# A change to a kernel

A Trainium2 kernel in raw Bass. Each change is traced through the code before it is run; then its result is given, and at the end why.

## The inputs

From the reference program:

~~~python
kernel_name = 'mk_conv_preact_d2_conv_nhwc512_r4_a4fb91'
~~~

The reference program's inputs, by name, type and shape:

~~~text
x: float32 [8, 56, 56, 128]
L0_conv_W_u: float32 [256, 128]
L0_conv_b_u: float32 [256]
L0_conv_W_v: float32 [256, 128]
L0_conv_b_v: float32 [256]
L0_conv_W_o: float32 [128, 256]
L0_conv_b_o: float32 [128]
L0_conv_rpe_in_w: float32 [128, 2]
L0_conv_rpe_in_b: float32 [128]
L0_conv_rpe_h_w: float32 [3, 128, 128]
L0_conv_rpe_h_b: float32 [3, 128]
L0_conv_rpe_out_w: float32 [256, 128]
L0_conv_rpe_out_b: float32 [256]
L1_conv_Wq: float32 [128, 128]
L1_conv_Wk: float32 [128, 128]
L1_conv_Wv: float32 [128, 128]
L1_conv_conv_w: float32 [128, 128, 1, 1]
L1_conv_proj_w: float32 [128, 128]
L1_conv_proj_b: float32 [128]
~~~

## The kernel

This version passes the check below. Parts that the changes do not touch are left out, as marked.

~~~python
from contextlib import ExitStack
import concourse.bass as bass
from concourse import mybir
BATCH, SIDE, CH = 8, 56, 128
TOK = SIDE * SIDE
EXP = 2 * CH
GROUP_CH = 4
TAPS = 2 * SIDE - 1
NFFT = 2 * SIDE
NF = NFFT // 2 + 1
HEADS, HD = 8, 16
TT = 112
TPC = 4
COLS = TT * TPC
NCH = TOK // COLS
RC = 4 * TAPS
NRC = TAPS * NFFT // RC
CC = 8
NCC = EXP // CC
PADW = 64
HK = 96
QKM = 2 * HD + 1
QKW = QKM + 1
# ... lines 24 to 27 left out
def bcast(ap, axis, n):
    shape = list(ap.shape)
    shape.insert(axis, n)
    return ap.unsqueeze(axis).to_broadcast(shape)
# ... lines 32 to 35 left out
def scratch(nc, t):
    def dram(name, shape):
        return nc.dram_tensor(name, shape, F32, kind="Internal").ap()
    t.XR = dram("x_rms", (BATCH, CH, TOK))
    t.V = dram("conv_in", (BATCH, SIDE, EXP, PADW))
    t.S = dram("shortcut", (BATCH, CH, TOK))
    t.G = dram("taps", (EXP, TAPS, NFFT))
    t.Y = dram("conv_out", (BATCH, EXP, TOK))
    t.X1 = dram("x_mid", (BATCH, CH, TOK))
    t.XN = dram("x_mid_normed", (BATCH, CH, TOK))
    t.VT = dram("v_heads", (BATCH * TOK, HD * HEADS))
    t.QK = dram("qk_heads", (BATCH * TOK, HEADS, QKW))
WEIGHT_TILES = 15
WU, WV, WO, RH, RO, WQ, WK, WVV, PW = 0, 2, 4, 6, 9, 11, 12, 13, 14
def load_weights(nc, t, k):
    with ExitStack() as ctx:
        raw = ctx.enter_context(nc.sbuf_tensor("w_raw", [128, WEIGHT_TILES, 128], F32))
        ps = [ctx.enter_context(nc.psum_tensor(f"w_ps{n}", [128, 512], F32)) for n in range(4)]
# ... lines 54 to 59 left out
        rows = [
            (WU, 2, t.L0_conv_W_u.rearrange("(a p) c -> p a c", p=128)),
            (WV, 2, t.L0_conv_W_v.rearrange("(a p) c -> p a c", p=128)),
            (WO, 2, t.L0_conv_W_o.rearrange("p (a c) -> p a c", a=2)),
            (RH, 3, t.L0_conv_rpe_h_w.rearrange("a p c -> p a c")),
            (RO, 2, t.L0_conv_rpe_out_w.rearrange("(a p) c -> p a c", p=128)),
            (WQ, 1, t.L1_conv_Wq), (WK, 1, t.L1_conv_Wk), (WVV, 1, t.L1_conv_Wv),
            (PW, 1, t.L1_conv_proj_w),
        ]
        biases = [
            (0, 2, t.L0_conv_b_u.rearrange("(a p) -> p a", p=128)),
            (2, 2, t.L0_conv_b_v.rearrange("(a p) -> p a", p=128)),
            (4, 1, t.L0_conv_b_o.rearrange("(a p) -> p a", p=128)),
            (5, 3, t.L0_conv_rpe_h_b.rearrange("a p -> p a")),
            (8, 2, t.L0_conv_rpe_out_b.rearrange("(a p) -> p a", p=128)),
        ]
        consts_in = [(k.ident[:], t.c_ident), (k.avg[:], t.c_avg), (k.fwd_h[:], t.c_fwd_h),
                     (k.fwd_w[:], t.c_fwd_w), (k.tap_p[:], t.c_tap_p), (k.tap_q[:], t.c_tap_q),
# ... lines 78 to 84 stand in the diff
                dst = raw[:, at:at + n, :] if n > 1 else raw[:, at, :]
                sp.dma_start(dst, src).then_inc(loaded, 16)
        @block.scalar
        def _(act):
            for at, n, src in biases:
                act.dma_start(k.bias[:, at:at + n], src, allow_slow_non_contiguous=True).then_inc(consts, 16)
            for dst, src in consts_in:
                act.dma_start(dst, src, allow_slow_non_contiguous=True).then_inc(consts, 16)
            act.wait_ge(consts, 16 * (len(biases) + len(consts_in)))
            act.wait_ge(loaded, 16 * len(rows))
        @block.vector
        def _(dve):
            dve.memset(k.ones[:], 1.0).then_inc(filled, 1)
            dve.wait_ge(filled, 1)
            for n in range(4):
                lo, hi = 4 * n, min(4 * n + 4, WEIGHT_TILES)
                dve.wait_ge(turned, n + 1)
                if n < 3:
                    dve.tensor_copy(k.w[:, lo:hi, :], ps[n][:, 0:128 * (hi - lo)].rearrange("p (a c) -> p a c", c=128)).then_inc(copied, 1)
            dve.tensor_copy(k.w[:, WK, :], ps[3][:, 0:128]).then_inc(copied, 1)
            dve.tensor_scalar(k.w[:, WVV, :].rearrange("p (d h) -> p d h", h=HEADS), ps[3][:, 128:256].rearrange("p (h d) -> p d h", h=HEADS),
                              2.0, None, ALU.mult).then_inc(copied, 1)
            dve.tensor_copy(k.w[:, PW, :], ps[3][:, 256:384]).then_inc(copied, 1)
            dve.wait_ge(copied, 6)
        @block.tensor
        def _(pe):
            pe.wait_ge(loaded, 16 * len(rows))
            pe.wait_ge(consts, 16 * (len(biases) + len(consts_in)))
            for n in range(4):
                lo, hi = 4 * n, min(4 * n + 4, WEIGHT_TILES)
                for m in range(lo, hi):
                    last = pe.transpose(ps[n][:, 128 * (m - lo):128 * (m - lo) + 128], raw[:, m, :], k.ident[:])
                last.then_inc(turned, 1)
class GroupStats:
    def __init__(self, ctx, nc, name):
        def sb(n, shape):
            return ctx.enter_context(nc.sbuf_tensor(f"{name}_{n}", shape, F32))
        def sem(n):
            return ctx.enter_context(nc.semaphore(f"{name}_{n}"))
# ... lines 124 to 132 left out
        self.ps = ctx.enter_context(nc.psum_tensor(f"{name}_ps", [128, 512], F32))
# ... lines 134 to 137 left out
    def on_vector(self, dve, b):
# ... lines 139 to 146 left out
        dve.tensor_tensor(self.dev2[:], self.dev[:], self.dev[:], ALU.mult).then_inc(self.s_dev2, 1)
        dve.wait_ge(self.s_dev_ps, b + 1)
        dve.tensor_tensor(self.var[:], self.ps[:, 2:3], self.gm[:, 1:2], ALU.add).then_inc(self.s_var, 1)
        dve.wait_ge(self.s_var, b + 1)
        dve.tensor_scalar(self.var[:], self.var[:], 1e-5, None, ALU.add).then_inc(self.s_var_eps, 1)
# ... lines 152 to 154 left out
        dve.tensor_scalar(self.shift[:], self.gm[:, 0:1], self.scale[:, 0:1], -1.0, ALU.mult, ALU.mult).then_inc(self.s_shift, 1)
# ... lines 156 to 164 left out
def project_in(nc, t, k):
    with ExitStack() as ctx:
        def sb(n, shape):
            return ctx.enter_context(nc.sbuf_tensor(n, shape, F32))
        def psum(n):
            return ctx.enter_context(nc.psum_tensor(n, [128, 512], F32))
        def sem(n):
            return ctx.enter_context(nc.semaphore(n))
        x_in = [sb(f"x_in{n}", [TT, NCH * TPC, CH]) for n in range(2)]
        xT, xg, xr, short = ([sb(f"{n}{m}", [128, TOK]) for m in range(2)] for n in ("xT", "xg", "xr", "short"))
# ... lines 175 to 179 left out
        ps_ss = psum("ps_sumsq")
        ps_t, ps_bc, ps_v = ([psum(f"{n}{m}") for m in range(2)] for n in ("ps_turn", "ps_bcast", "ps_v"))
# ... lines 182 to 201 left out
        def _(sp):
            with sp.Fori(0, BATCH // 2) as i:
                for a in range(2):
                    b = i * 2 + a
                    sp.wait_ge(x_turned, b * NCH + NCH)
                    src = t.x_rows[bass.ds(b * TOK, TOK), :]
# ... lines 208 to 213 left out
        def _(pe):
            pe.sem_inc(x_turned, 2 * NCH)
            pe.sem_inc(ss_ready, 2)
            def body(b, a, turn, norm, project):
                if turn:
                    pe.wait_ge(x_loaded[a], (b + 2 - a) * 8 + 16)
                for c in range(NCH + 1):
                    if c < NCH and project:
                        pe.wait_ge(rinv_ready, b + 1)
                        for m in range(TPC):
                            last = pe.transpose(ps_bc[c % 2][:, m * TT:(m + 1) * TT], rinv[:, c * TPC + m:c * TPC + m + 1].to_broadcast([TT, 128]),
                                                k.ident[0:TT, 0:TT])
                        last.then_inc(bc_ready, 1)
                    if c < NCH and turn:
                        pe.wait_ge(x_copied, (b + 2) * NCH + c + 1)
                        for m in range(TPC):
                            last = pe.transpose(ps_t[(a * NCH + c) % 2][:, m * TT:(m + 1) * TT], x_in[a][:, c * TPC + m, :], k.ident[0:TT, 0:TT])
                        last.then_inc(x_turned, 1)
                    if c and norm:
                        pe.wait_ge(sq_ready, (b + 1) * NCH + c)
                        for m in range(TPC):
                            last = pe.matmul(ps_ss[0:TT, (c - 1) * TPC + m:(c - 1) * TPC + m + 1], sq[(c - 1) % 2][:, m * TT:(m + 1) * TT], k.ones[:, 0:1],
                                             start=True, stop=True)
                        last.then_inc(ss_ready, 1)
# ... lines 238 to 246 left out
        def _(act):
# ... lines 248 to 254 left out
            def body(b, a, turn, norm, project):
# ... lines 256 to 262 left out
                def store(c):
                    n = (a * NCH + c) % 2
                    act.wait_ge(v_ready, (b * NCH + c) * 2 + 4)
                    for h in range(2):
                        dst = t.V[bass.ds(b, 1), c * ROWS:(c + 1) * ROWS, h * 128:(h + 1) * 128, :]
                        act.dma_start(dst.rearrange("b r c w -> c (b r) w"), v_sb[n][:, h]).then_inc(v_stored[n], 16)
                if turn:
                    act.wait_ge(copies_read, b + 3)
                for c in range(NCH + 2):
                    if c > 1 and project:
                        silu(c - 2)
                    if c < NCH and turn:
                        act.wait_ge(x_turned, (b + 4) * NCH + c + 1)
                        act.activation(xT[a][:, cols(c)], ps_t[(a * NCH + c) % 2][:, 0:COLS], ACT.Copy).then_inc(x_copied, 1)
# ... lines 277 to 280 left out
                    if c > 1 and project:
                        store(c - 2)
                if turn:
                    gs.on_scalar(act, b + 2)
                if norm:
                    act.wait_ge(ss_ready, (b + 2) * NCH + 2)
                    act.activation(rt[:], ps_ss[0:TT, 0:NCH * TPC], ACT.Sqrt, scale=1.0 / CH).then_inc(rt_ready, 1)
# ... lines 288 to 298 left out
        def _(dve):
            dve.sem_inc(copies_read, 2)
            dve.sem_inc(xr_ready, 1)
            def body(b, a, turn, norm, project):
# ... lines 303 to 308 left out
                for c in range(NCH + 1):
                    if c and project:
                        dve.wait_ge(bc_ready, b * NCH + c)
                        dve.tensor_tensor(xr[a][:, cols(c - 1)], xg[a][:, cols(c - 1)], ps_bc[(c - 1) % 2][:, 0:COLS], ALU.mult).then_inc(xr_ready, 1)
                    if c < NCH and norm:
                        dve.tensor_scalar(xg[1 - a][:, cols(c)], xT[1 - a][:, cols(c)], gs.scale[:, 0:1], gs.shift[:, 0:1], ALU.mult, ALU.add)\
# ... lines 315 to 318 left out
                    if c < NCH and norm:
                        dve.wait_ge(xg_ready, (b + 1) * NCH + c + 1)
                        dve.scalar_tensor_tensor(out=short[1 - a][:, cols(c)], in0=xT[1 - a][:, cols(c)], scalar=k.bias[:, 4:5],
                                                 in1=xg[1 - a][:, cols(c)], op0=ALU.add, op1=ALU.add).then_inc(short_ready, 1)
# ... lines 323 to 327 left out
                if norm:
                    dve.wait_ge(rt_ready, b + 2)
                    dve.tensor_scalar(rt_eps[:], rt[:], 1e-8, None, ALU.add).then_inc(eps_ready, 1)
# ... lines 331 to 334 left out
def make_taps(nc, t, k):
    with ExitStack() as ctx:
        def sb(n, shape):
            return ctx.enter_context(nc.sbuf_tensor(n, shape, F32))
        def psum(n):
            return ctx.enter_context(nc.psum_tensor(n, [128, 512], F32))
        def sem(n):
            return ctx.enter_context(nc.semaphore(n))
        W = 4
        STEPS = NRC // W
        ROUNDS = 4
        LAST = (ROUNDS - 1) * STEPS
# ... lines 347 to 349 left out
        hb = sb("rpe_h_b4", [128, ROUNDS - 1, 128])
# ... lines 351 to 354 left out
        ps_t = [psum(f"ps_pos{n}") for n in range(5)]
        ps_ss = psum("ps_pos_ss")
        ps_bc = [psum(f"ps_pos_bc{n}") for n in range(2)]
# ... lines 358 to 383 left out
        def _(pe):
            def linear(i, m):
# ... lines 386 to 389 left out
                if r == 0:
                    rows = slice(32 * m, 32 * m + 3)
                    pe.matmul(ps_t[j % 5][:, 0:RC], rpe4[rows, :], coords[rows, s, :], start=True, stop=True).then_inc(lin, 1)
                else:
                    if m == 0 and s == 0:
                        pe.wait_ge(relu, i * W)
                    pe.matmul(ps_t[j % 5][:, 0:RC], k.w[:, RH + r - 1, :], acts[:, at_cols(s * W + m)], start=True, stop=False)
# ... lines 397 to 402 left out
            def sums(i):
# ... lines 404 to 406 left out
                for m in range(W):
                    last = pe.matmul(ps_ss[32 * m:32 * m + 32, 0:RC], k.ones[:, 0:32], sq[i % 2 * W + m][:], start=True, stop=True)
                last.then_inc(ss, 1)
# ... lines 410 to 418 left out
            for i in range(ROUNDS * STEPS + 3):
                steps = i < ROUNDS * STEPS
                if steps:
                    linear(i, 0)
                if 0 <= i - 2 < ROUNDS * STEPS:
# ... lines 424 to 435 left out
            for at in range(NRC):
                pe.wait_ge(act_r, at + 1)
                for h in range(2):
                    if at >= 2:
                        pe.wait_ge(g_hi if h else g_lo, at - 1)
                    else:
                        pe.wait_ge(relu, ROUNDS * NRC)
                    pe.matmul(ps_t[2 * (at % 2) + h][:, 0:RC], k.w[:, RO + h, :], acts[:, at_cols(at)], start=True, stop=True).then_inc(g_ps, 1)
        @block.scalar
        def _(act):
# ... lines 446 to 454 left out
            def root(i):
# ... lines 456 to 458 left out
                act.activation(rt[i % 2][:], ps_ss[:, 0:RC], ACT.Sqrt, scale=1.0 / CH).then_inc(rt_s, 1)
            for i in range(ROUNDS * STEPS + 2):
                if i >= 2:
                    root(i - 2)
                if i < ROUNDS * STEPS:
# ... lines 464 to 470 left out
        def _(dve):
# ... lines 472 to 478 left out
            def update(i):
                s = i % STEPS
                dve.wait_ge(rt_s, i + 1)
                if i < STEPS:
                    dve.tensor_scalar(norm[:, s, :], rt[i % 2][:], 1e-8, None, ALU.add).then_inc(n_r, 1)
                else:
                    dve.wait_ge(n_r, i - STEPS + 1)
                    dve.scalar_tensor_tensor(out=norm[:, s, :], in0=norm[:, s, :], scalar=1e-8, in1=rt[i % 2][:], op0=ALU.mult, op1=ALU.add).then_inc(n_r, 1)
# ... lines 487 to 491 left out
            def normalize(i):
                for m in range(W):
# ... lines 494 to 496 left out
                    dve.tensor_tensor(acts[:, at_cols(at)], acts[:, at_cols(at)], ps_bc[at % 2][:, 0:RC], ALU.mult).then_inc(act_r, 1)
            for i in range(ROUNDS * STEPS + 3):
                if 0 <= i - 2 < ROUNDS * STEPS:
# ... lines 500 to 502 left out
                if i < ROUNDS * STEPS:
                    rectify(i)
            for at in range(NRC):
# ... lines 506 to 508 left out
                dve.tensor_scalar(taps[at % 4][:, 1, :], ps_t[2 * (at % 2) + 1][:, 0:RC], k.bias[:, 9:10], None, ALU.add).then_inc(g_hi, 1)
def convolve(nc, t, k):
    PC = CC * NF
    with ExitStack() as ctx:
        def sb(n, shape):
            return ctx.enter_context(nc.sbuf_tensor(n, shape, F32))
        def psum(n):
            return ctx.enter_context(nc.psum_tensor(n, [128, 512], F32))
        def sem(n):
            return ctx.enter_context(nc.semaphore(n))
# ... lines 519 to 527 left out
        ps_g, ps_x, ps_q, ps_y = psum("ps_g"), psum("ps_x"), psum("ps_q"), psum("ps_y")
        ps_z = [[psum(f"ps_z{m}{n}") for n in range(2)] for m in range(2)]
# ... lines 530 to 565 left out
        def _(pe):
            pe.sem_inc(x_ps, 2)
            def taps(c, part):
# ... lines 569 to 572 left out
                if part < 2:
                    for x in range(4):
                        last = pe.matmul(ps_g[0:TAPS, x * 2 * NF:(x + 1) * 2 * NF], g_in[:, 4 * part + x, :], k.tap_p[:], start=True, stop=True)
                else:
                    for ri in range(2):
                        last = pe.matmul(ps_g[0:NFFT, 0:PC], k.tap_q[:, 2 * (part - 2) + ri, :],
                                         g_half[:, ri].rearrange("p c f -> p (c f)"), start=(ri == 0), stop=(ri == 1))
                last.then_inc(g_ps, 1)
            def image_h(n, b):
                pe.wait_ge(v_loaded[b % 2], (n - b) * 8 + (b // 2 + 1) * 16)
                pe.wait_ge(x_half_r, n + 1)
                for c in range(CC // 2):
                    last = pe.matmul(ps_x[0:120, c * 2 * NF:(c + 1) * 2 * NF], v_in[b % 2][:, c * 2 * PADW:c * 2 * PADW + 120], k.fwd_h[:],
                                     start=True, stop=True)
                last.then_inc(x_ps, 1)
            def image_w(n, b):
                pe.wait_ge(x_half_r, n + 2)
                pe.wait_ge(terms_r, n + 1)
                for x in range(2):
                    last = pe.matmul(ps_z[b % 2][x][0:NFFT, 0:PC], k.fwd_w[:, x, :], x_half[b % 2][:].rearrange("p c a f -> p (c a f)"), start=True, stop=True)
                last.then_inc(z_ps, 1)
            def back_w(n, b):
                pe.wait_ge(prod_r, n * 2 + 4)
                for c in range(CC // 2):
                    for x in range(2):
                        last = pe.matmul(ps_q[0:2 * NF, c * NFFT:(c + 1) * NFFT], prod[b % 2][:, x, c * 2 * NF:(c + 1) * 2 * NF],
                                         k.inv_w[:, x, :], start=(x == 0), stop=(x == 1))
                last.then_inc(q_ps, 1)
            def back_h(n):
                pe.wait_ge(q_r, n + 1)
                pe.wait_ge(y_r, n + 1)
                for x in range(2):
                    last = pe.matmul(ps_y[0:2 * SIDE, 0:CC // 2 * SIDE], k.inv_h[:, x, :], q_half[:, :, x, :],
                                     start=(x == 0), stop=(x == 1))
                last.then_inc(y_ps, 1)
# ... lines 608 to 627 left out
        def _(act):
# ... lines 629 to 631 left out
            def copy_x(n, b):
                act.wait_ge(x_ps, n + 3)
                for a, lo in ((0, 0), (1, 64)):
                    for x, to in ((0, 0), (1, 64)):
                        src = ps_x[lo:lo + SIDE, 0:PC].rearrange("p (c x f) -> p c x f", x=2, f=NF)[:, :, x]
                        last = act.activation(x_half[b % 2][to:to + SIDE, :, a], src, ACT.Copy)
                last.then_inc(x_half_r, 1)
            def copy_taps(c, a, part):
                act.wait_ge(g_ps, c * 4 + part + 1)
                if part < 2:
                    act.activation(g_half[:, :, 4 * part:4 * part + 4, :].rearrange("p r c f -> p c r f"),
                                   ps_g[0:TAPS, 0:PC].rearrange("p (c r f) -> p c r f", r=2, f=NF), ACT.Copy).then_inc(g_read, 1)
                else:
                    act.wait_ge(spec_read, c + 1)
                    act.activation(spec[a % 2][:, part - 2, :], ps_g[0:NFFT, 0:PC], ACT.Copy).then_inc(g_read, 1)
            def store(c, b):
                act.wait_ge(y_r, c * BATCH + b + 2)
                dst = t.Y[b, bass.ds(c * CC, CC), :].rearrange("(c a) (h w) -> a h c w", a=2, w=SIDE)
                for x in range(2):
                    act.dma_start(dst[x], y_sb[b % 2][x * SIDE:(x + 1) * SIDE]).then_inc(y_stored[b % 2], 16)
# ... lines 652 to 656 left out
            def body(c, a):
                for b in range(BATCH):
                    n = c * BATCH + b
                    act.wait_ge(q_ps, n + 1)
                    act.activation(q_half[:].rearrange("p c r w -> p (c r w)"), ps_q[0:2 * NF, 0:CC // 2 * NFFT], ACT.Copy).then_inc(q_r, 1)
# ... lines 662 to 665 left out
                    if b:
                        store(c, b - 1)
                store(c, BATCH - 1)
# ... lines 669 to 672 left out
        def _(dve):
# ... lines 674 to 677 left out
            def multiply(n, b, a):
                dve.wait_ge(z_ps, n + 1)
                dve.wait_ge(prod_r, n * 2 + 2)
                for x, s, z in ((0, 0, 0), (1, 1, 1), (2, 0, 1), (3, 1, 0)):
                    last = dve.tensor_tensor(terms[:, x, :], spec[a][:, s, :], ps_z[b % 2][z][0:NFFT, 0:PC], ALU.mult)
                last.then_inc(terms_r, 1)
                dve.wait_ge(terms_r, n + 3)
                dve.tensor_tensor(prod[b % 2][:, 0, :], terms[:, 0, :], terms[:, 1, :], ALU.subtract).then_inc(prod_r, 1)
                dve.tensor_tensor(prod[b % 2][:, 1, :], terms[:, 2, :], terms[:, 3, :], ALU.add).then_inc(prod_r, 1)
# ... lines 687 to 703 left out
def project_out(nc, t, k):
    with ExitStack() as ctx:
        def sb(n, shape):
            return ctx.enter_context(nc.sbuf_tensor(n, shape, F32))
        def psum(n):
            return ctx.enter_context(nc.psum_tensor(n, [128, 512], F32))
        def sem(n):
            return ctx.enter_context(nc.semaphore(n))
        PARTS = ((0, 3), (3, NCH))
        xr = [sb(f"xr_in{n}", [128, TOK]) for n in range(2)]
        y = [sb(f"y{n}", [128, 2, TOK]) for n in range(2)]
        s = [sb(f"s{n}", [128, TOK]) for n in range(2)]
        u = [sb(f"u{n}", [128, 2, COLS]) for n in range(2)]
        z = [sb(f"z{n}", [128, 2, COLS]) for n in range(2)]
        x1 = [sb(f"x1_{n}", [128, TOK]) for n in range(2)]
        xn = sb("xn1", [128, TOK])
        gs = GroupStats(ctx, nc, "gn1")
        ps_u = [psum(f"ps_u{n}") for n in range(4)]
        ps = [psum(f"ps_wo{n}") for n in range(2)]
        loaded = [sem(f"chunk_loaded{n}") for n in range(2 * len(PARTS))]
        u_ps, u_ready, z_ready, o_ps, x1_ready, xn_ready = (sem(n) for n in ("u_ps", "u_ready", "z_ready", "wo_ps", "x1_ready", "xn_ready"))
# ... lines 725 to 739 left out
        def _(sp):
            def load(b, a):
                for x, (lo, hi) in enumerate(PARTS):
                    at, part = slice(lo * COLS, hi * COLS), loaded[a * len(PARTS) + x]
# ... lines 744 to 747 left out
            def store(b, a):
                sp.wait_ge(x1_ready, b * NCH + 3 * NCH)
                sp.dma_start(t.X1[bass.ds(b, 1)].rearrange("b p t -> (b p) t"), x1[a][:]).then_inc(x1_stored[a], 16)
                sp.wait_ge(xn_ready, b * 4 + 12)
                sp.dma_start(t.XN[bass.ds(b, 1)].rearrange("b p t -> (b p) t"), xn[:]).then_inc(xn_stored, 16)
            for a in range(2):
                load(a, a)
            with sp.Fori(1, BATCH // 2) as i:
                for a in range(2):
                    load(i * 2 + a, a)
                    store(i * 2 + a - 2, a)
            for a in range(2):
                store(BATCH - 2 + a, a)
        @block.tensor
        def _(pe):
            def gate(b, at):
                n, m = b * NCH + at, at % 2
                for x, (lo, hi) in enumerate(PARTS):
                    if at % NCH == lo:
# ... lines 767 to 770 left out
            def body(b, a):
                for c in range(NCH):
# ... lines 773 to 775 left out
                    for h in range(2):
                        last = pe.matmul(ps[m][:, 0:COLS], k.w[:, WO + h, :], z[m][:, h, :], start=(h == 0), stop=(h == 1))
                    last.then_inc(o_ps, 1)
# ... lines 779 to 785 left out
        def _(dve):
            dve.sem_inc(x1_ready, 2 * NCH)
            dve.sem_inc(z_ready, 2)
            def gated(b, at):
                n = b * NCH + at
                dve.wait_ge(u_ready, n * 2 + 6)
                dve.tensor_tensor(z[at % 2][:], u[at % 2][:], y[at // NCH % 2][:, :, cols(at % NCH)], ALU.mult).then_inc(z_ready, 1)
            def body(b, a):
                dve.wait_ge(x1_stored[a], (b - a) * 8 + 16)
                dve.wait_ge(xn_ready, b * 4 + 4)
                for c in range(NCH):
# ... lines 797 to 799 left out
                    dve.wait_ge(o_ps, n + 1)
                    dve.tensor_tensor(x1[a][:, cols(c)], s[a][:, cols(c)], ps[m][:, 0:COLS], ALU.add).then_inc(x1_ready, 1)
                    dve.wait_ge(x1_ready, n + 2 * NCH + 1)
                    dve.bn_stats(gs.parts[:, c, :], x1[a][:, cols(c)]).then_inc(gs.s_parts, 1)
# ... lines 804 to 808 left out
        def _(pool):
            def body(b, a):
# ... lines 811 to 813 left out
                for m in range(4):
                    at = slice(m * TOK // 4, (m + 1) * TOK // 4)
                    pool.tensor_scalar(xn[:, at], x1[a][:, at], gs.scale[:, 0:1], gs.shift[:, 0:1], ALU.mult, ALU.add).then_inc(xn_ready, 1)
# ... lines 817 to 830 left out
            def body(b, a):
                for c in range(NCH):
                    if inside(b * NCH + c + 2):
                        silu(b - a, a * NCH + c + 2)
                gs.on_scalar(act, b)
            silu(0, 0)
            silu(0, 1)
            images(act, body)
            for m in range(2):
                act.wait_ge(x1_stored[m], 16 * (BATCH // 2 + 1))
            act.wait_ge(xn_stored, 16 * (BATCH + 1))
def attend(nc, t, k):
    TB, BPB, GB, GU = 112, 4, 28, 14
    NB = BATCH * TOK // (TB * BPB)
    NU = 2 * NB
    UPI = NU // BATCH
# ... lines 847 to 853 stand in the diff
        def psum(n, shape=(128, 512)):
            return ctx.enter_context(nc.psum_tensor(n, list(shape), F32))
        def sem(n):
            return ctx.enter_context(nc.semaphore(n))
        xn = [sb(f"xn_in{m}", [128, BPB * TB]) for m in range(3)]
        qkv = [sb(f"qkv{m}", [TB, BPB, 3 * CH]) for m in range(2)]
        sq = [sb(f"sq{m}", [TB, 2, 3 * CH]) for m in range(2)]
        nsq, nsc, nrm, rn = ([sb(f"{n}{m}", [TB, BPB, 24]) for m in range(2)] for n in ("nsq", "nsq_c", "nrm", "rnorm"))
        st_v = [sb(f"st_v{m}", [TB, BPB, CH]) for m in range(2)]
        st_qk = [sb(f"st_qk{m}", [TB, BPB, HEADS, QKW]) for m in range(2)]
        vb = [sb(f"v_blocks{m}", [128, GB, 2, 64]) for m in range(NIN)]
        kb = [sb(f"k_blocks{m}", [128, GU, HD, 4]) for m in range(2)]
        qk = [sb(f"qk_rows{m}", [128, GB + 1, QKW]) for m in range(NIN)]
        ex = [sb(f"s_exp{m}", [128, GU, 64]) for m in range(2)]
        eb = [sb(f"e_blocks{m}", [128, GU, 64]) for m in range(2)]
        dsq, wgt = ([sb(f"{n}{m}", [128, GU, 1]) for m in range(2)] for n in ("d_sq", "d_sq_inv"))
        qm = [sb(f"q_mixed{m}", [128, GU + 3, HD]) for m in range(2)]
        km = [sb(f"k_mixed{m}", [128, GU, HD]) for m in range(2)]
# ... lines 872 to 899 stand in the diff
        def _(sp):
            def load_xn(n):
                if n >= 3:
                    sp.wait_ge(qkv_ps, (n - 2) * BPB)
                b, c = n // NCH, n % NCH
                sp.dma_start(xn[n % 3][:], t.XN[b, :, c * BPB * TB:(c + 1) * BPB * TB]).then_inc(xn_loaded[n % 3], 16)
            def turn(n):
                at = slice(n * BPB * TB, (n + 1) * BPB * TB)
                m = n % NIN
                if n < NIN:
                    sp.wait_ge(cleared, m + 1)
                else:
                    sp.wait_ge(o_r, 2 * (n - NIN) + 2)
                sp.wait_ge(st_stored[n % 2], 32 * (n // 2 + 1))
                v = t.VT[at].rearrange("(g r a q) (d h) -> a q d g r h", q=4, r=2, a=2, h=HEADS)
                for a in range(2):
# ... lines 916 to 918 left out
                sp.dma_start(qk[m][:, 0:GB, :], t.QK[at].rearrange("(g n) h x -> (n h) g x", n=16)).then_inc(in_loaded[m], 16)
            for n in range(3):
                load_xn(n)
            for n in range(NB):
                if n + 3 < NB:
# ... lines 924 to 926 left out
        def _(pool):
            for m in range(NIN):
                pool.memset(qk[m][:, GB:, :], 0.0)
                pool.memset(vb[m][:], 0.0).then_inc(cleared, 1)
            for i in range(NU):
# ... lines 932 to 934 left out
                pool.tensor_tensor(kb[i % 2][:], bcast(km[i % 2][:], 3, 4), bcast(bcast(k.same4[:], 1, HD), 1, GU), ALU.mult).then_inc(k_r, 1)
        @block.tensor
        def _(pe):
            def project(bk):
                n, j = bk // BPB, bk % BPB
                if j == 0:
                    pe.wait_ge(xn_loaded[n % 3], 16 * (n // 3 + 1))
                if bk >= 2:
                    pe.wait_ge(qkv_read, bk - 1)
                pe.matmul((ps_f if bk % 2 else ps_a)[0:TB, 0:3 * CH], xn[n % 3][:, j * TB:(j + 1) * TB], k.w[:, WQ:WQ + 3, :].rearrange("p a c -> p (a c)"),
                          start=True, stop=True).then_inc(qkv_ps, 1)
            def groups(i):
                return [(g, i % 2 * GU + g) for g in range(GU)]
            def scores(i):
                n = i // 2
                if i % 2 == 0:
# ... lines 951 to 956 stand in the diff
                        to = ps_s[64 * a:64 * a + 64, g // 7, g % 7 * 64:g % 7 * 64 + 64]
                        last = pe.matmul(to, v[:, gb, a, :], v[:, gb, a, :], start=True, stop=True)
                last.then_inc(s_ps, 1)
            def mix(i):
                n = i // 2
                pe.wait_ge(e_r, i + 1)
                if i:
                    pe.wait_ge(q_r, i)
                    pe.wait_ge(km_r, i)
                for g, gb in groups(i):
                    for a in range(2):
                        rows = slice(64 * a, 64 * a + 64)
                        last = pe.matmul(ps_m[rows, g * QKM:g * QKM + 64], eb[i % 2][rows, g, :], strided(qk[n % NIN][rows], gb * QKW, [[1, 64]]), start=True, stop=True)
                last.then_inc(m_ps, 1)
            def logits(i):
                pe.wait_ge(q_r, i + 1)
                pe.wait_ge(k_r, i + 1)
                if i:
                    pe.wait_ge(l_exp, i)
                for g in range(GU):
                    for s in range(4):
                        rows, half = slice(32 * s, 32 * s + 32), 64 * (s % 2)
                        last = pe.matmul(ps_l[half:half + 64, s // 2, g * HD:g * HD + 64], kb[i % 2][rows, g].rearrange("p d m -> p (d m)"), qm[i % 2][rows, g:g + 4, :],
                                         start=True, stop=True)
                last.then_inc(l_ps, 1)
# ... lines 982 to 1007 stand in the diff
            for i in range(ROUNDS):
                bk = AHEAD * BPB + 2 * i
                if unit(i + 1):
                    scores(i + 1)
                if unit(i - 2):
                    outputs(i - 2)
                if unit(i):
# ... lines 1015 to 1027 stand in the diff
            def copy_in(bk):
                n, j = bk // BPB, bk % BPB
                act.wait_ge(qkv_ps, bk + 1)
                if bk >= 4:
                    act.wait_ge(nsq_r, bk // 2 - 1)
                if j == 0 and n >= 2:
                    act.wait_ge(st_r, n - 1)
                to, ps = sq[bk // 2 % 2][:, j % 2], (ps_f if bk % 2 else ps_a)[0:TB, 0:3 * CH]
                act.activation(to[:, 0:2 * CH], ps[:, 0:2 * CH], ACT.Square)
                act.activation(to[:, 2 * CH:].rearrange("p (h d) -> p d h", h=HEADS), ps[:, 2 * CH:].rearrange("p (d h) -> p d h", h=HEADS), ACT.Square)
                act.activation(qkv[n % 2][:, j, :], ps, ACT.Copy).then_inc(qkv_read, 1)
            def root(n):
                act.wait_ge(nsc_r, n + 1)
                act.activation(nrm[n % 2][:], nsc[n % 2][:], ACT.Sqrt).then_inc(nrm_r, 1)
            def store_heads(n):
                at = slice(n * BPB * TB, (n + 1) * BPB * TB)
                act.wait_ge(st_r, n + 1)
                act.dma_start(t.VT[at].rearrange("(j p) x -> p j x", p=TB), st_v[n % 2][:]).then_inc(st_stored[n % 2], 16)
                act.dma_start(t.QK[at].rearrange("(j p) h x -> p j (h x)", p=TB), st_qk[n % 2][:].rearrange("p j h x -> p j (h x)")).then_inc(st_stored[n % 2], 16)
            def exp_s(i):
                act.wait_ge(s_ps, i + 1)
                if i >= 2:
                    act.wait_ge(e_r, i - 1)
                act.activation(ex[i % 2][:].rearrange("p (j g) x -> p j (g x)", j=2), ps_s[:, :, 0:GU // 2 * 64], ACT.Exp).then_inc(s_exp, 1)
            def exp_l(i):
                act.wait_ge(l_ps, i + 1)
                if i >= 2:
                    act.wait_ge(p_r, i - 1)
                act.activation(pe_[i % 2][:].rearrange("p r g e -> p r (g e)"), ps_l[:, :, 0:GU * HD], ACT.Exp).then_inc(l_exp, 1)
            def leave_mix(i):
                ps = ps_m[:, 0:GU * QKM].rearrange("p (g x) -> p g x", x=QKM)
                act.wait_ge(m_ps, i + 1)
                if i >= 2:
                    act.wait_ge(q_r, i - 1)
# ... lines 1062 to 1075 stand in the diff
                    if bk // BPB + 1 < AHEAD:
                        root(bk // BPB)
                    if bk // BPB:
                        store_heads(bk // BPB - 1)
            exp_s(0)
            for i in range(ROUNDS + 1):
                bk = AHEAD * BPB + 2 * i
                if i % 2 == 0 and i // 2 + AHEAD - 1 < NB:
                    root(i // 2 + AHEAD - 1)
                if unit(i + 1):
                    exp_s(i + 1)
                if i % 2 == 1 and i // 2 + AHEAD - 1 < NB:
                    store_heads(i // 2 + AHEAD - 1)
                if unit(i):
# ... lines 1090 to 1102 stand in the diff
                n, a = pr // 2, pr % 2
                dve.wait_ge(qkv_read, pr * 2 + 2)
                dve.tensor_reduce(nsq[n % 2][:, 2 * a:2 * a + 2, :], sq[pr % 2][:].rearrange("p j (h d) -> p j h d", d=HD), AX, ALU.add).then_inc(nsq_r, 1)
            def clamp(n):
                dve.wait_ge(nsq_r, 2 * n + 2)
                dve.tensor_scalar(nsc[n % 2][:], nsq[n % 2][:], 1e-24, None, ALU.max).then_inc(nsc_r, 1)
            def normalize(n):
                a = n % 2
                dve.wait_ge(nrm_r, n + 1)
                dve.reciprocal(rn[a][:], nrm[a][:]).then_inc(rn_r, 1)
                if n >= 2:
                    dve.wait_ge(st_stored[a], 32 * (n // 2))
                dve.tensor_copy(st_qk[a][:, :, :, QKM], nrm[a][:, :, 16:24])
                dve.wait_ge(rn_r, n + 1)
                for x, at in ((0, 0), (1, HD + 1)):
                    dve.tensor_tensor(st_qk[a][:, :, :, at:at + HD], qkv[a][:, :, x * CH:(x + 1) * CH].rearrange("p j (h d) -> p j h d", d=HD),
                                      bcast(rn[a][:, :, 8 * x:8 * x + 8], 3, HD), ALU.mult)
                dve.tensor_tensor(st_v[a][:].rearrange("p j (d h) -> p j d h", h=HEADS), qkv[a][:, :, 2 * CH:].rearrange("p j (d h) -> p j d h", h=HEADS),
                                  bcast(rn[a][:, :, 16:24], 2, HD), ALU.mult).then_inc(st_r, 1)
            def mask(i):
                dve.wait_ge(s_exp, i + 1)
                if i >= 2:
                    dve.wait_ge(m_ps, i - 1)
                dve.tensor_tensor(eb[i % 2][:], ex[i % 2][:], bcast(k.same8[:], 1, GU), ALU.mult).then_inc(e_r, 1)
            def weigh(i):
                a = i % 2
                ps = ps_m[:, 0:GU * QKM].rearrange("p (g x) -> p g x", x=QKM)
                dve.wait_ge(d_r, i + 1)
                dve.reciprocal(wgt[a][:], dsq[a][:]).then_inc(w_r, 1)
                dve.wait_ge(w_r, i + 1)
                dve.wait_ge(km_r, i + 1)
                if i >= 2:
                    dve.wait_ge(l_ps, i - 1)
                dve.tensor_tensor(qm[a][:, 0:GU, :], ps[:, :, 0:HD], wgt[a][:].to_broadcast([128, GU, HD]), ALU.mult).then_inc(q_r, 1)
            def divide(i):
                a = i % 2
                dve.wait_ge(l_exp, i + 1)
                dve.tensor_reduce(zs[a][:], pe_[a][:], AX, ALU.add).then_inc(z_r, 1)
                dve.wait_ge(z_r, i + 1)
                dve.reciprocal(zi[a][:], zs[a][:]).then_inc(zi_r, 1)
                dve.wait_ge(zi_r, i + 1)
                if i >= 2:
# ... lines 1145 to 1163 stand in the diff
                dve.memset(st_qk[m][:, :, :, HD:HD + 1], 1.0)
            for pr in range(AHEAD * 2):
                squares(pr)
                if pr % 2:
                    clamp(pr // 2)
                    if pr // 2:
                        normalize(pr // 2 - 1)
            mask(0)
            for i in range(ROUNDS):
                if unit(i + 1):
                    mask(i + 1)
                if unit(i - 2):
                    leave(i - 2)
                if unit(i):
# ... lines 1178 to 1185 stand in the diff
                    if pr % 2:
                        clamp(pr // 2)
                if i % 2 == 0 and i // 2 + AHEAD - 1 < NB:
                    normalize(i // 2 + AHEAD - 1)
def build(nc, t):
    scratch(nc, t)
    with ExitStack() as ctx:
        k = Net()
        def sb(n, shape):
            return ctx.enter_context(nc.sbuf_tensor(n, shape, F32))
        k.w = sb("weights", [128, WEIGHT_TILES, 128])
# ... lines 1197 to 1203 stand in the diff
        k.inv_w, k.inv_h = sb("inv_w", [NFFT, 2, NFFT]), sb("inv_h", [2 * NF, 2, 2 * SIDE])
        load_weights(nc, t, k)
        project_in(nc, t, k)
        make_taps(nc, t, k)
        convolve(nc, t, k)
        project_out(nc, t, k)
        attend(nc, t, k)
def tables():
    import numpy as np
    two_pi = 2.0 * np.pi / NFFT
    f, g, m = np.arange(NF), np.arange(NFFT), np.arange(SIDE)
    taps = np.arange(TAPS) - (SIDE - 1)
    c = {}
    c["c_ident"] = np.eye(128)
    c["c_avg"] = np.kron(np.eye(128 // GROUP_CH), np.full((GROUP_CH, GROUP_CH), 1.0 / GROUP_CH))
    a = two_pi * np.outer(m, f)
# ... lines 1220 to 1245 left out
_INS = ['x', 'L0_conv_W_u', 'L0_conv_b_u', 'L0_conv_W_v', 'L0_conv_b_v', 'L0_conv_W_o', 'L0_conv_b_o', 'L0_conv_rpe_in_w',
        'L0_conv_rpe_in_b', 'L0_conv_rpe_h_w', 'L0_conv_rpe_h_b', 'L0_conv_rpe_out_w', 'L0_conv_rpe_out_b', 'L1_conv_Wq',
        'L1_conv_Wk', 'L1_conv_Wv', 'L1_conv_proj_w', 'L1_conv_proj_b']
def kernel(**inputs):
# ... lines 1250 to 1260 left out
    out = nc.dram_tensor("out_0", (BATCH, SIDE, SIDE, CH), F32, kind="ExternalOutput").ap()
    t.x_rows = t.x.rearrange("b h w c -> (b h w) c")
    t.out_rows = out.rearrange("b h w c -> (b h w) c")
# ... lines 1264 to 1266 left out
~~~

## The check

Each version is built for the chip and then run in the instruction-level simulator with its race detector on. The run must end, and the outputs must be finite and agree with the reference within bounds. A version can fail by a data race, a semaphore race, a deadlock, NaN or inf, wrong values, a read of memory that it has not written, or a refusal by the build. The simulator fills memory that was never written with NaN and refuses most reads of bytes that still belong to an earlier tile.

## Change 1, to the kernel above

~~~diff
--- before.py
+++ after.py
@@ -78,7 +78,7 @@
                      (k.inv_w[:], t.c_inv_w), (k.inv_h[:], t.c_inv_h), (k.same4[:], t.c_same4), (k.same8[:], t.c_same8),
                      (k.rpe_in[0:2, :], t.L0_conv_rpe_in_w.rearrange("o i -> i o")),
                      (k.rpe_in[2:3, :], t.L0_conv_rpe_in_b.rearrange("(a o) -> a o", a=1)),
-                     (k.proj_b[:], t.L1_conv_proj_b.rearrange("(a o) -> a o", a=1).to_broadcast([128, CH]))]
+                     (k.proj_b[:], t.L1_conv_proj_b.rearrange("(p a) -> p a", a=1))]
         @block.sync
         def _(sp):
             for at, n, src in rows:
@@ -847,7 +847,6 @@
     AHEAD = 4
     NIN = 4
     RPI = TOK // 16
-    RH = RPI // 2
     with ExitStack() as ctx:
         def sb(n, shape):
             return ctx.enter_context(nc.sbuf_tensor(n, shape, F32))
@@ -872,28 +871,24 @@
         pe_ = [sb(f"p_exp{m}", [128, 2, GU, HD]) for m in range(2)]
         zs, zi = ([sb(f"{n}{m}", [128, 2, GU]) for m in range(2)] for n in ("z_sum", "z_inv"))
         pn = [sb(f"p_norm{m}", [128, 2, GU + 3, HD]) for m in range(2)]
-        oT = [sb(f"oT{m}", [128, HD, RPI]) for m in range(2)]
-        x1 = sb("x1_in", [128, TOK])
-        res = [sb(f"res{m}", [RH, 4, CH]) for m in range(4)]
-        ps_a, ps_m, ps_o, ps_f = (psum(n) for n in ("ps_qkv", "ps_mix", "ps_o", "ps_qkv_fin"))
+        oT, y1 = ([sb(f"{n}{m}", [128, HD, GU]) for m in range(2)] for n in ("oT", "y_fin"))
+        x1 = [sb(f"x1_in{m}", [128, HD, RPI]) for m in range(2)]
+        res = [sb(f"res{m}", [TB, 2, CH]) for m in range(3)]
+        ps_a, ps_m, ps_o, ps_f = (psum(n) for n in ("ps_qkv_even", "ps_mix", "ps_o", "ps_qkv_odd"))
         ps_s, ps_l = psum("ps_s", (128, 2, 512)), psum("ps_l", (128, 2, 512))
         xn_loaded = [sem(f"xn_loaded{m}") for m in range(3)]
         st_stored = [sem(f"st_stored{m}") for m in range(2)]
         in_loaded = [sem(f"in_loaded{m}") for m in range(NIN)]
-        x1_loaded = sem("x1_loaded")
-        out_stored = [sem(f"out_stored{m}") for m in range(4)]
+        x1_loaded = [sem(f"x1_loaded{m}") for m in range(2)]
+        out_stored = [sem(f"out_stored{m}") for m in range(3)]
         cleared, k_r, qkv_ps, qkv_read = sem("cleared"), sem("k_blocks_ready"), sem("qkv_ps"), sem("qkv_read")
         nsq_r, nsc_r, nrm_r, rn_r, st_r = (sem(n) for n in ("nsq_ready", "nsq_clamped", "nrm_ready", "rnorm_ready", "st_ready"))
         s_ps, s_exp, e_r = sem("s_ps"), sem("s_exp_ready"), sem("e_ready")
         m_ps, d_r, w_r, q_r, km_r = (sem(n) for n in ("mix_ps", "d_sq_ready", "d_sq_inv_ready", "q_mixed_ready", "k_mixed_ready"))
         l_ps, l_exp, z_r, zi_r, p_r = (sem(n) for n in ("l_ps", "l_exp_ready", "z_ready", "z_inv_ready", "p_ready"))
-        o_ps, o_r, f_ps, f_r = (sem(n) for n in ("o_ps", "o_ready", "fin_ps", "fin_ready"))
+        o_ps, o_r, f_ps, f_r, t_ps, t_r = (sem(n) for n in ("o_ps", "o_ready", "fin_ps", "fin_ready", "turned_ps", "turned_ready"))
         block = ctx.enter_context(nc.Block())
-        FINS = {}
-        for b in range(BATCH):
-            for u in range(8):
-                FINS[(b + 1) * UPI + 3 + u] = (b, u)
-        ROUNDS = (BATCH) * UPI + 3 + 8
+        ROUNDS = NU + 4
         def unit(i):
             return 0 <= i < NU
         @block.sync
@@ -951,6 +946,8 @@
                     pe.wait_ge(in_loaded[n % NIN], 144 * (n // NIN + 1))
                 if i:
                     pe.wait_ge(s_exp, i)
+                if i >= 4:
+                    pe.wait_ge(f_r, i - 3)
                 v = vb[n % NIN]
                 for g, gb in groups(i):
                     for a in range(2):
@@ -982,26 +979,24 @@
             def outputs(i):
                 n = i // 2
                 pe.wait_ge(p_r, i + 1)
-                if i:
-                    pe.wait_ge(o_r, i)
+                if i >= 2:
+                    pe.wait_ge(t_r, i - 1)
                 for g, gb in groups(i):
                     for a in range(2):
                         last = pe.matmul(ps_o[64 * a:64 * a + 64, g * HD:g * HD + 64], vb[n % NIN][:, gb, a, :], pn[i % 2][:, a, g:g + 4, :], start=True, stop=True)
                 last.then_inc(o_ps, 1)
-            def final(b, u):
-                lo, e0 = u // 4 * RH, u % 4 * 4
-                if u == 0:
-                    pe.wait_ge(o_r, (b + 1) * UPI)
-                    pe.wait_ge(x1_loaded, 16 * (b + 1))
-                if b * 8 + u:
-                    pe.wait_ge(f_r, b * 8 + u)
-                pe.wait_ge(qkv_read, min(NB * BPB, AHEAD * BPB + 2 * (b * UPI + UPI + 3 + u)))
-                for e in range(4):
-                    to = ps_f[0:RH, e * CH:(e + 1) * CH]
-                    pe.matmul(to, oT[b % 2][:, e0 + e, lo:lo + RH], k.w[:, PW, :], start=True, stop=False)
-                    at = (e0 + e) * RPI + lo
-                    last = pe.matmul(to, x1[:, at:at + RH], k.ident[:], start=False, stop=True)
-                last.then_inc(f_ps, 1)
+            def turn_out(i):
+                pe.wait_ge(f_r, i + 1)
+                pe.wait_ge(o_r, min(i + 2, NU))
+                if i:
+                    pe.wait_ge(t_r, i)
+                for h in range(2):
+                    last = pe.transpose(ps_o[0:TB, h * CH:(h + 1) * CH], y1[i % 2][:, 8 * h:8 * h + 8, :].rearrange("p e g -> p (e g)"), k.ident[:])
+                last.then_inc(t_ps, 1)
+            def final(i):
+                pe.wait_ge(o_r, i + 1)
+                pe.wait_ge(s_exp, min(i + 4, NU))
+                pe.matmul(ps_s[:, 0, 0:HD * GU], k.w[:, PW, :], oT[i % 2][:].rearrange("p e g -> p (e g)"), start=True, stop=True).then_inc(f_ps, 1)
             for bk in range(AHEAD * BPB):
                 project(bk)
             scores(0)
@@ -1015,13 +1010,12 @@
                     mix(i)
                 if unit(i - 1):
                     logits(i - 1)
-                if i in FINS:
-                    final(*FINS[i])
+                if unit(i - 3):
+                    turn_out(i - 3)
+                if unit(i - 2):
+                    final(i - 2)
                 if bk < NB * BPB:
                     project(bk)
-                    if i in FINS:
-                        b, u = FINS[i]
-                        pe.wait_ge(f_r, b * 8 + u + 1)
                     project(bk + 1)
         @block.scalar
         def _(act):
@@ -1062,14 +1056,25 @@
                     act.wait_ge(k_r, i - 1)
                 act.activation(dsq[i % 2][:], ps[:, :, HD:HD + 1], ACT.Square).then_inc(d_r, 1)
                 act.activation(km[i % 2][:], ps[:, :, HD + 1:], ACT.Copy).then_inc(km_r, 1)
-            def store(b, u):
-                act.wait_ge(f_r, b * 8 + u + 1)
-                lo, e0 = u // 4 * RH, u % 4 * 4
-                rows = t.out_rows[b * TOK:(b + 1) * TOK].rearrange("(e r) c -> r e c", e=HD)
-                act.dma_start(rows[lo:lo + RH, e0:e0 + 4, :], res[u % 4][:]).then_inc(out_stored[u % 4], 16)
-                if u == 7 and b + 1 < BATCH:
-                    act.dma_start(x1[:], t.X1[b + 1]).then_inc(x1_loaded, 16)
-            act.dma_start(x1[:], t.X1[0]).then_inc(x1_loaded, 16)
+            def load_x1(b):
+                act.dma_start(x1[b % 2][:].rearrange("p e r -> p (e r)"), t.X1[b]).then_inc(x1_loaded[b % 2], 16)
+            def copy_out(i):
+                m = i % 3
+                act.wait_ge(t_ps, i + 1)
+                if i >= 3:
+                    act.wait_ge(out_stored[m], 32 * (i // 3))
+                act.activation(res[m][:].rearrange("p h c -> p (h c)"), ps_o[0:TB, 0:2 * CH], ACT.Copy).then_inc(t_r, 1)
+            def store(i):
+                m, b, r0 = i % 3, i // UPI, i % UPI * GU
+                act.wait_ge(t_r, i + 1)
+                rows = t.out_rows[b * TOK:(b + 1) * TOK].rearrange("(h e r) c -> h e r c", h=2, e=8)
+                for h in range(2):
+                    act.dma_start(rows[h, :, r0:r0 + GU, :], res[m][:, h, :]).then_inc(out_stored[m], 16)
+                if i % UPI == UPI - 1 and b + 2 < BATCH:
+                    act.wait_ge(f_r, (b + 1) * UPI)
+                    load_x1(b + 2)
+            for b in range(2):
+                load_x1(b)
             for bk in range(AHEAD * BPB):
                 copy_in(bk)
                 if bk % BPB == BPB - 1:
@@ -1090,13 +1095,15 @@
                     leave_mix(i)
                 if unit(i - 1):
                     exp_l(i - 1)
+                if unit(i - 3):
+                    copy_out(i - 3)
                 if bk < NB * BPB:
                     copy_in(bk)
                     copy_in(bk + 1)
-                if i in FINS:
-                    store(*FINS[i])
-            for m in range(4):
-                act.wait_ge(out_stored[m], 16 * 2 * BATCH)
+                if unit(i - 3):
+                    store(i - 3)
+            for m in range(3):
+                act.wait_ge(out_stored[m], 32 * ((NU - 1 - m) // 3 + 1))
         @block.vector
         def _(dve):
             def squares(pr):
@@ -1145,19 +1152,21 @@
                     dve.wait_ge(o_ps, i - 1)
                 dve.tensor_tensor(pn[a][:, :, 0:GU, :], pe_[a][:], bcast(zi[a][:], 3, HD), ALU.mult).then_inc(p_r, 1)
             def leave(i):
+                n, g0 = i // 2, i % 2 * GU
+                dve.wait_ge(o_ps, i + 1)
+                if i >= 2:
+                    dve.wait_ge(f_ps, i - 1)
+                dve.tensor_tensor(oT[i % 2][:].rearrange("p e g -> p g e"), ps_o[:, 0:GU * HD].rearrange("p (g e) -> p g e", e=HD),
+                                  qk[n % NIN][:, g0:g0 + GU, QKM:QKM + 1].to_broadcast([128, GU, HD]), ALU.mult).then_inc(o_r, 1)
+            def add(i):
                 b, r0 = i // UPI, i % UPI * GU
-                dve.wait_ge(o_ps, i + 1)
-                if i % UPI == 0 and b >= 2:
-                    dve.wait_ge(f_ps, 8 * (b - 1))
-                n, g0 = i // 2, i % 2 * GU
-                dve.tensor_tensor(oT[b % 2][:, :, r0:r0 + GU].rearrange("p e g -> p g e"), ps_o[:, 0:GU * HD].rearrange("p (g e) -> p g e", e=HD),
-                                  qk[n % NIN][:, g0:g0 + GU, QKM:QKM + 1].to_broadcast([128, GU, HD]), ALU.mult).then_inc(o_r, 1)
-            def add_bias(b, u):
-                dve.wait_ge(f_ps, b * 8 + u + 1)
-                at = b * 8 + u
-                if at >= 4:
-                    dve.wait_ge(out_stored[u % 4], 16 * (at // 4))
-                dve.tensor_tensor(res[u % 4][:], ps_f[0:RH, :].rearrange("p (e c) -> p e c", c=CH), bcast(k.proj_b[0:RH, :], 1, 4), ALU.add).then_inc(f_r, 1)
+                dve.wait_ge(f_ps, i + 1)
+                if i % UPI == 0:
+                    dve.wait_ge(x1_loaded[b % 2], 16 * (b // 2 + 1))
+                if i >= 2:
+                    dve.wait_ge(t_ps, i - 1)
+                dve.scalar_tensor_tensor(out=y1[i % 2][:], in0=ps_s[:, 0, 0:HD * GU].rearrange("p (e g) -> p e g", g=GU), scalar=k.proj_b[:, 0:1],
+                                         in1=x1[b % 2][:, :, r0:r0 + GU], op0=ALU.add, op1=ALU.add).then_inc(f_r, 1)
             for m in range(2):
                 dve.memset(qm[m][:, GU:, :], 0.0)
                 dve.memset(pn[m][:, :, GU:, :], 0.0)
@@ -1178,8 +1187,8 @@
                     weigh(i)
                 if unit(i - 1):
                     divide(i - 1)
-                if i in FINS:
-                    add_bias(*FINS[i])
+                if unit(i - 2):
+                    add(i - 2)
                 pr = AHEAD * 2 + i
                 if pr < NB * 2:
                     squares(pr)
@@ -1197,7 +1206,7 @@
         k.bias = sb("biases", [128, 10])
         k.ident, k.avg, k.ones = sb("ident", [128, 128]), sb("group_avg", [128, 128]), sb("ones", [128, 128])
         k.rpe_in = sb("rpe_in", [3, 128])
-        k.proj_b = sb("proj_b", [128, CH])
+        k.proj_b = sb("proj_b", [128, 1])
         k.same4, k.same8 = sb("same_of_4", [128, 4]), sb("same_of_8", [128, 64])
         k.fwd_h, k.fwd_w = sb("fwd_h", [HK, 2 * NF]), sb("fwd_w", [120, 2, NFFT])
         k.tap_p, k.tap_q = sb("tap_p", [TAPS, 2 * NF]), sb("tap_q", [TAPS, 4, NFFT])
~~~

### Trace

1. Hunks in order.
   - `k.proj_b` load becomes `"(p a) -> p a"`, one value per partition.
   - The local `RH` in `attend` is dropped.
   - `oT` shrinks, `y1` is new, `x1` becomes two buffers, `res` becomes three of [112, 2, 128]. `x1_loaded` becomes two semaphores and `out_stored` three. `t_ps` and `t_r` are new, and `ROUNDS = NU + 4`.
   - `scores` gains an `f_r` wait. `outputs` trades `o_r` for `t_r`.
   - `final` is rewritten to write `ps_s` bank 0. `turn_out` is new and writes `ps_o`. The PE loop calls `turn_out(i - 3)` and `final(i - 2)` in place of the `FINS` calls.
   - ACT gets `load_x1`, `copy_out` and `store`, with a new loop and final waits.
   - DVE `leave` is changed and `add` replaces `add_bias`.
   - The `k.proj_b` tile becomes [128, 1].

2. Constants. TOK = 3136, NB = 25088/448 = 56, NU = 112, UPI = 14, RPI = 196, ROUNDS = 116. The last `store(i - 3)` and `turn_out(i - 3)` fall in round 114, inside the loop. The ACT loop runs one trip more, harmlessly.

3. Names and space. Does any line still use the local `RH`, which would now silently mean the global 6? Its uses were `res`, `final`, `store` and `add_bias`, all replaced. Space: `oT` 25088 + `x1` 12544 + `res` 8192 = 45824 bytes leave; `oT`/`y1` 3584 + `x1` 25088 + `res` 3072 = 31744 arrive. SBUF use shrinks. PSUM stays at four single banks and two pairs, eight in all.

4. Arithmetic of the projection. Before: `oT.T @ W`, plus `x1.T @ ident`, plus a row bias. Now the stationary operand is `k.w[:, PW, :]` and the moving one is `oT` [128, 224], so the result is channel by token, W.T @ oT. `add` forms (ps + proj_b[c]) + x1[c, token]. The bias therefore belongs on the partition, which the [128, 1] load from `"(p a) -> p a"` gives. One input is in PSUM, the other and the pointer scalar are in SBUF, all at partition 0. That is legal for the Vector engine, since only two PSUM tensor inputs would be a fault.

5. Token order. `oT` columns are e*14+g. `x1[b % 2][:, :, r0:r0 + GU]` is token e*196 + r0 + g, matching the old `(e0 + e) * RPI + lo`. The transpose of `y1[:, 8h:8h+8, :]` takes [128, 112] with a 128-wide identity to `ps_o[0:112, h*128:...]`, so the partition is e*14+g. `rows[h, :, r0:r0 + GU, :]` with `"(h e r) c"` is token (8h+e)*196 + r0+g. The order agrees, and 14 units of 14 cover r = 0..195.

6. DMA shapes in `store`: the destination is [8, 14, 128], the source [112, 128]. Both hold 14336 elements in the same order. Whether the builder insists on equal shapes is not shown by any printed line, and the Trainium skill does not say. The source's own pattern steps partitions in dim 0 only; the blocking is on the DRAM side. This remains a residual risk rather than a finding.

7. `ps_s` bank 0, shared by scores and `final`. In round r PE runs scores(r+1), then final(r-2). final(j) waits `s_exp >= min(j + 4, NU)`. For j = 0 in round 2 that is 4, so exp_s(3) has read scores(3). Next, scores(4) in round 3 waits `f_r >= 1`, so add(0) has read. Middle: final(48) waits s_exp 52; scores(52) waits f_r 49.
   At the end, scores stop: final(109) in round 111 has no scores(112) before it. Could it overwrite bank 0 while add(108) reads it? turn_out(108), just before it on PE, waits `f_r >= 109`. final(110) and final(111) follow turn_out(109) and turn_out(110) likewise. The bank is protected by that order of calls.

8. `ps_o`, shared by outputs and turn_out. The removed wait was `o_r >= i`. outputs(1), round 3: has leave(0) read? final(0) on PE in round 2 waited `o_r >= 1`. outputs(2), round 4: turn_out(0) waited `o_r >= 2` in round 3, and `t_r >= 1` covers copy_out(0). Middle: turn_out(50) waits o_r 52, meaning leave(51) has read outputs(51); outputs(52) waits t_r 51, copy_out(50). End: turn_out(110) waits o_r 112; turn_out(111) waits f_r 112, o_r 112 and t_r 111. Every handover has a wait, so no bank collision between PE, DVE and ACT arises here.

9. SBUF reuse. leave(i) rewrites `oT[i%2]` after `f_ps >= i - 1`, final(i-2) done. add(i) rewrites `y1[i%2]` after `t_ps >= i - 1`, turn_out(i-2) done. copy_out(3) waits out_stored[0] 32, both DMAs of store(0). The full total is awaited, as the DMA page requires when two transfers share a semaphore. Final totals: m = 0 has units 0..111, 38 of them, and the formula gives 38; m = 1 and m = 2 give 37 and have 37.

10. `x1`. Image b+2 loads after `f_r >= (b + 1) * UPI`: for b = 0, 14 adds have read the buffer. add(28) waits x1_loaded[0] 32, add(14) waits x1_loaded[1] 16. The first read always follows a full load, and no second load on one semaphore starts before the first is consumed.

11. `ps_f`, now only the odd projections. The removed in-loop `f_r` wait kept the odd projection from overwriting what `final` wrote there before `add_bias` had read it. project(bk) still waits `qkv_read >= bk - 1`, which covers copy_in(bk-2), the last reader of the same bank. Nothing else writes `ps_f`.

12. Deadlock, round r. scores(r+1) needs exp_s(r) and add(r-3), both of round r-1. outputs(r-2) needs divide(r-2) and copy_out(r-4), round r-1. turn_out(r-3) needs leave(r-2) of round r, which follows mask(r+1); that needs exp_s(r+1), needing scores(r+1), already issued, and mask(r-1) of round r-2. leave needs outputs(r-2), already issued. final(r-2) needs the same pair. ACT copy_out(r-3) needs turn_out, which comes before the projections; copy_in needs projections that follow final. DVE add(r-2) needs final(r-2) and turn_out(r-4), and squares follows with copy_in. store(r-3) at an image's end waits f_r >= r-2, add(r-3) of round r-1. No edge points to a later round. Does SP close a cycle? turn(n) needs leave(2n-7), DVE round 2n-5, while scores(2n) runs in round 2n-1, so no.

13. V-block reuse. SP rewrites `vb` and `qk` after `o_r >= 2*(n-NIN)+2`; leave still increments `o_r` once per unit after outputs read `vb` and as it reads `qk`. The meaning of `o_r` is unchanged.

14. Weighing. No race, cycle, missing write or wrong index was found. The riskiest new access is `final` writing `ps_s` bank 0 at the tail, closed by `pe.wait_ge(f_r, i + 1)` in turn_out. The remaining doubt is the unequal DMA shapes in `store`. The forecast is that the version should pass.

Verdict before the run: it passes the check (chance of passing: 83 in 100).

### Result

The version passed the check. It also gave the right result on a Trainium2 chip.

## Why change 1 passed

A near version failed with a data race:

~~~text
PsumBankConflict: PSUM bank conflict (core 0): PE WRITE(ps_o) and the earlier Activation READ(ps_o) both use PSUM bank 2, partitions 0-31, and nothing orders them: the earlier instruction is Activation instruction #4221 and engine PE is only synchronized with Activation instructions through #4218.
Prior Instruction I-30314 : ACT Activation wait:S[out_stored2]>=1152 out=[dt.float32@res2_set:[[256, 112], [1, 256]]] in=[dt.float32@ps_o_set:[[512, 112], [1, 256]], 0, 1, 0] func=ActivationFunctionType.Copy  update:S[turned_ready]++1
[cut]
~~~

From that version to this one:

~~~diff
--- before.py
+++ after.py
@@ -989,4 +989,6 @@
                 pe.wait_ge(f_r, i + 1)
                 pe.wait_ge(o_r, min(i + 2, NU))
+                if i:
+                    pe.wait_ge(t_r, i)
                 for h in range(2):
                     last = pe.transpose(ps_o[0:TB, h * CH:(h + 1) * CH], y1[i % 2][:, 8 * h:8 * h + 8, :].rearrange("p e g -> p (e g)"), k.ident[:])
~~~

The tightest place is `ps_o`. PE writes it in `outputs` and `turn_out`, DVE reads it in `leave`, and ACT reads it in `copy_out`. `turn_out(i)` must follow `copy_out(i - 1)`.

For most of the run another call provides this order. `outputs(i + 1)` comes earlier in the same round and waits `t_r >= i`. The last such call is `outputs(111)` in round 113. In round 114 `turn_out(111)` runs with no `outputs` before it. Its waits `f_r >= 112` and `o_r >= 112` come from DVE instructions that need no `copy_out(110)`. Only `pe.wait_ge(t_r, i)`, here 111, orders it after that read.

The near version lacks exactly that wait. The ACT instruction in its message waits `S[out_stored2]>=1152`. Since 1152 = 32 * 36, m = 2 and i // 3 = 36, it is `copy_out(110)` writing `res2`. The PE write is likely the first transpose of `turn_out(111)`; the message names only `PE WRITE(ps_o)`.

The deciding rule, in the message and the Trainium skill's PSUM page, is that two engines on one bank and quadrant need an order. The skill reports a collision error on the chip; the near version on a chip is not run.

The trace in hindsight. The forecast was right. Step 8 decided it: it walked to the end of the unit sequence and listed "t_r 111" for `turn_out(111)`, the value the near version lacks. It did not say that this wait is redundant for the earlier units, where `outputs(i + 1)` already waits `t_r >= i`. Step 14 named `ps_s` as the riskiest access, while the near run points to the `ps_o` tail. The pass settles the open doubt of step 6: the builder accepted the [8, 14, 128] destination with the [112, 128] source, and the output was right in the simulator and on the chip.

To carry over. When a pipelined loop makes two producers share one PSUM bank, check the last units separately: a wait carried by one producer stops protecting the other once the first has no units left.
